# A change to a kernel

A Trainium2 kernel in raw Bass. Each change is traced through the code before it is run; then its result is given, and at the end why.

## The inputs

From the reference program:

~~~python
kernel_name = 'mk_flamingo_gated_d1_seqx_r8_52c833'
~~~

The reference program's inputs, by name, type and shape:

~~~text
x: float32 [64, 64, 256]
ctx_512: float32 [64, 64, 64]
g_xattn: float32 [1]
g_ffn: float32 [1]
L0_xattn_Wq: float32 [256, 256]
L0_xattn_Wkv_expand: float32 [512, 64]
L0_xattn_Wout: float32 [256, 256]
L0_ffn_W_up: float32 [1024, 256]
L0_ffn_b_up: float32 [1024]
L0_ffn_W_down: float32 [128, 1024]
L0_ffn_b_down: float32 [128]
L0_ffn_W_q: float32 [1024, 128]
L0_ffn_keys: float32 [8, 45, 2, 64]
L0_ffn_down_embed: float32 [2048, 128]
L0_ffn_up_embed: float32 [2048, 256]
~~~

## The kernel

This version passes the check below. Parts that the changes do not touch are left out, as marked.

~~~python
import concourse.bass as bass
from concourse import mybir
from contextlib import ExitStack
TOKENS, DM, CTX = 4096, 256, 64
SEQ, HEADS, HD = 64, 16, 16
DUP, DP = 1024, 128
RH, NK, K8 = 8, 45, 8
SLOTS = RH * K8
NE, R = 2048, 128
C = NE // R
TILE = 128
TILES = TOKENS // TILE
Q = TILE // 2
EPS = 1e-5
MASKED = -1e30
def flamingo_layer(nc, x, ctx_512, g_xattn, g_ffn, Wq, Wkv, Wout, W_up, b_up, W_down, b_down, W_r,
                   keys, down_embed, up_embed, out):
    F, H, U = mybir.dt.float32, mybir.dt.bfloat16, mybir.dt.uint32
    ALU, ACT, AX = mybir.AluOpType, mybir.ActivationFunctionType, mybir.AxisListType
    x_d = x.rearrange("b s d -> (b s) d").rearrange("(t p) d -> t p d", p=TILE)
    ctx_d = ctx_512.rearrange("b s d -> (b s) d").rearrange("(t p) d -> t p d", p=TILE)
    out_d = out.rearrange("b s d -> (b s) d").rearrange("(t p) d -> t p d", p=TILE)
    rows_d = nc.dram_tensor("expert_rows", (2, Q, 2, SLOTS), H, kind="Internal").ap()
    es = ExitStack()
    with es:
        def sb(name, shape, dt=F):
            return es.enter_context(nc.sbuf_tensor(name, shape, dt))
        def sem(name):
            return es.enter_context(nc.semaphore(name))
        ident = sb("ident", [128, 128])
# ... lines 31 to 44 left out
        WdT = sb("WdT", [128, DUP // 128, DP])
# ... lines 46 to 59 left out
        xn = sb("xn", [128, DM])
        xnT = sb("xnT", [128, 2, TILE])
        ctxT = sb("ctxT", [2 * CTX, 2, 2, SEQ])
        qT = sb("qT", [128, 2, TILE])
        k_diag = sb("k_diag", [128, 2, 2, 4, SEQ])
        v_diag = sb("v_diag", [128, 2, 8, 2, HD])
        smax = sb("smax", [128, HEADS])
        P = sb("P", [128, HEADS, SEQ])
        PT = sb("PT", [128, 8, TILE])
        up_act = sb("up_act", [128, 8, TILE])
        rsum = sb("rsum", [128, HEADS])
        rinv = sb("rinv", [128, HEADS])
        r_wide = sb("r_wide", [128, HEADS, HD])
        rT = sb("rT", [128, 2, TILE])
        oT = sb("oT", [128, 2, TILE])
        x1 = sb("x1", [128, 2, DM])
        xn2T = sb("xn2T", [128, 2, TILE])
        up_t = up_act
        hT = sb("hT", [DP, TILE])
        sims = sb("sims", [128, 2, 2 * RH, NK])
        z = sb("z", [R, 2, TILE, C])
        zl = sb("zl", [R, 2, TILE, C])
        zll = sb("zll", [R, 2, TILE, C], H)
        x1k = sb("x1k", [128, 2, DM])
        top = sb("top", [128, 2 * RH, K8])
        topi = sb("topi", [128, 2 * RH, K8], U)
# ... lines 86 to 117 left out
        banks = [es.enter_context(nc.psum_tensor(f"bank{i}", [128, 512], F)) for i in range(8)]
        bT, bD, bG0, bG1, bS0, bS1, bP0, bP1 = banks
        bG, bS, bP = (bG0, bG1), (bS0, bS1), (bP0, bP1)
        gather_banks, late_gather_banks = (bG0, bG1, bG0, bG1), (bS0, bS1, bP0, bP1)
        wq_n = P[:, 0:8, :].rearrange("p h k -> p (h k)").rearrange("p (a k) -> p a k", a=2)
        wo_n = up_act[:, 0:4, :].rearrange("p a t -> p (a t)").rearrange("p (a k) -> p a k", a=2)
        wkv_n = PT[:, 0:4, :].rearrange("p a (b k) -> p a b k", b=2)
        z_flat = [z[:, n, :, :].rearrange("p t c -> p (t c)") for n in range(2)]
        zl_flat = [zl[:, n, :, :].rearrange("p t c -> p (t c)") for n in range(2)]
        wup_n = z_flat[0].rearrange("p (a k) -> p a k", a=8)
        wdn_n = z_flat[1][:, 0:DUP]
        wr_n = zl_flat[1][:, 0:1024].rearrange("p (h n) -> p h n", h=8)
        keys_n = zl_flat[1][:, 1024:2048].rearrange("p (h n) -> p h n", h=8)
        de_n = zl_flat[0].rearrange("p (c d) -> p c d", c=C)
        keysT = z_flat[1][:, 1024:2048].rearrange("p (h n) -> p h n", h=8)[:, :, 0:NK]
        S = {n: sem(n) for n in (
            "wq_in wkv_in wo_in wup_in wdn_in router_in de_in ue_in small_in "
            "const_step ident_ok consts gate_done wT_pe wT_dve wT_act simw_pe simw_done "
            "x_in0 x_in1 ctx_in0 ctx_in1 stats stats2 eps_ok rstd_ok xn_ok xT_pe xT_sb ctxT_sb q_pe v_pe q_sb v_sb0 v_sb1 "
            "kdiag s_pe max0 max1 exp0 exp1 pt_pe0 pt_pe1 pt_sb0 pt_sb1 av_pe rinv_ok rw_ok rT_pe rT_sb o_ok "
            "wo_pe x1_ok lstats lstats2 leps_ok lrstd_ok xn2_ok x2T_pe x2T_sb "
            "up_pe0 up_pe1 pre0 pre1 tanh0 tanh1 act0 act1 hid_pe hid_sb sim_pe0 sim_pe1 sim_sb0 sim_sb1 "
            "z_pe0 z_pe1 z_pe2 z_pe3 z_sb0 z_sb1 z_sb2 z_sb3 "
            "zl_ok zll_ok x1k_ok top_v top_i rep_ok sums_ok best_v best_i b_ok ab_ok eq_ok pick_ok tree4 tree2 xy_ok "
            "e_ok rci_ok rh_ok rdup_ok dif_ok ex_ok exs_ok exr_ok p_ok sm_pe sm_ok rows_out "
            "rows_in0 rows_in1 hotrT0 hotrT1 hotr_in0 hotr_in1 hotc g_pe0 g_pe1 g_pe2 g_pe3 gm0 gm1 gm2 gm3 zs0 zs1 zs2 zs3 zp_ok zt_ok u_ok uh1 uh2 uh3 ul_ok "
            "uc0 uc1 uc2 w_pe0 w_pe1 w_pe2 w_pe3 w_sb0 w_sb1 w_sb2 w_sb3 out_pe y_ok y_out0 y_out1"
        ).split()}
        class Tile:
            def __init__(self, eng, t):
                self.eng, self.t, self.pair = eng, t, t // 2
            @property
            def last(self):
                return self.t == TILES - 1
            @property
            def late(self):
                return self.t >= TILES - 2
            def wait(self, name):
                self.eng.wait_ge(S[name], self.t + 1)
            def wait_dma(self, name, n=1):
                self.eng.wait_ge(S[name], 16 * n * (self.t + 1))
            def wait_dma_side(self, name):
                self.eng.wait_ge(S[name], 16 * (self.pair + 1))
            def free(self, name, n=1):
                if self.t > 0:
                    self.eng.wait_ge(S[name], n * self.t)
            def free2(self, name):
                if self.t > 1:
                    self.eng.wait_ge(S[name], self.t - 1)
            def free_dma_side(self, name):
                if self.pair > 0:
                    self.eng.wait_ge(S[name], 16 * self.pair)
        DEPTH = 5
        def one_turn(eng, turn, i):
            tiles = [Tile(eng, i - d) if 0 <= i - d < TILES else None for d in range(DEPTH)]
            turn(*tiles, (i - 1) % 2)
        def start(eng, turn, i):
            one_turn(eng, turn, i)
        def pipeline(eng, turn):
            def at(i):
                one_turn(eng, turn, i)
            for i in range(2, TILES + DEPTH - 1):
                at(i)
        def top_half(ap):
            return ap.bitcast(H)[:, :, 1::2]
# ... lines 183 to 202 left out
        WQ, WKV, WO, WUP, WDN, DE, KEYS = 0, 1, 2, range(3, 7), range(7, 9), range(9, 13), range(13, 15)
        BY_ACT = [WKV, *DE, *KEYS]
        def weights_bank(n):
            return bG[n % 2]
        def copy_weights(eng, n):
            _, _, srcs, dst, scale = groups[n]
            eng.wait_ge(S["wT_pe"], n + 1)
            rows, w = srcs[0].shape[1], srcs[0].shape[0]
            src = weights_bank(n)[0:rows, :].rearrange("p (a w) -> p a w", w=128)[:, 0:len(srcs), 0:w]
            if n in BY_ACT:
                nc.scalar.activation(dst, src, ACT.Copy, scale=scale).then_inc(S["wT_act"], 1)
            elif scale == 1.0:
                nc.vector.tensor_copy(dst, src).then_inc(S["wT_dve"], 1)
            else:
                nc.vector.tensor_scalar(dst, src, scale, None, ALU.mult).then_inc(S["wT_dve"], 1)
        block = es.enter_context(nc.Block())
        @block.sync
        def _(sp):
            def turn(L, A, Fw, B, Ct, side):
                if L:
# ... lines 223 to 225 left out
                    L.free2("xT_pe")
                    sp.dma_start(ct[:, ls, :, :], ctx_d[L.t:L.t + 1, :, :].rearrange("a p d -> p a d").to_broadcast([128, 2, CTX])).then_inc(S[f"ctx_in{ls}"], 16)
                if B:
                    B.wait("rh_ok")
                    for half in range(2):
                        sp.dma_start(rows_d[side, :, half, :], r_h[half * Q:half * Q + Q, :]).then_inc(S["rows_out"], 16)
                    B.wait_dma("rows_out", 2)
                    B.free("g_pe3")
# ... lines 234 to 257 left out
            start(sp, turn, 1)
            sp.dma_start(gates[:, 0:1], g_xattn.rearrange("(a b) -> a b", b=1).to_broadcast([128, 1])).then_inc(S["small_in"], 16)
            sp.dma_start(gates[:, 1:2], g_ffn.rearrange("(a b) -> a b", b=1).to_broadcast([128, 1])).then_inc(S["small_in"], 16)
            sp.dma_start(bup_sb[:, :], b_up.rearrange("(a p) -> p a", p=128), allow_slow_non_contiguous=True).then_inc(S["small_in"], 16)
            sp.dma_start(bdn_sb[:, :], b_down.rearrange("(p a) -> p a", a=1)).then_inc(S["small_in"], 16)
            sp.dma_start(wdn_n, W_down).then_inc(S["wdn_in"], 16)
# ... lines 264 to 274 left out
        def _(pool):
# ... lines 276 to 296 left out
            def step(ins):
                ins.then_inc(S["const_step"], 1)
                steps[0] += 1
                pool.wait_ge(S["const_step"], steps[0])
# ... lines 301 to 319 left out
            pool.wait_ge(S["ident_ok"], 1)
            nc.gpsimd.tensor_copy(ident_h[:, :], ident[:, :]).then_inc(S["consts"], 1)
            step(nc.gpsimd.memset(uc[:, :, :, :], 0.0))
            step(nc.gpsimd.iota(col_iota[:, :], pattern=[[1, C]], base=0, channel_multiplier=0, **small))
# ... lines 324 to 328 left out
        def _(act):
            def turn(L, A, Fw, B, Ct, side):
                def copy(dst, src, done, scale=1.0):
                    nc.scalar.activation(dst, src, ACT.Copy, scale=scale).then_inc(S[done], 1)
                def up_silu(n):
                    Fw.wait(f"up_pe{n}")
                    Fw.free("hid_pe")
                    for m in range(4):
                        c = 4 * n + m
                        last = nc.scalar.activation(up_act[:, c, :], bS[n][:, 128 * m:128 * m + 128], ACT.Silu,
                                                    bias=bup_sb[:, c:c + 1])
                    last.then_inc(S[f"act{n}"], 1)
                def up_bias(n):
                    Fw.wait(f"up_pe{n}")
                    Fw.wait("pt_pe1")
                    Fw.free("hid_pe")
                    pre, bank = up_pre_fill, bG[n]
                    for m in range(4):
                        c = 4 * n + m
                        last = nc.scalar.activation(pre[:, c, :], bank[:, 128 * m:128 * m + 128], ACT.Identity,
                                                    bias=bup_sb[:, c:c + 1])
                    last.then_inc(S[f"pre{n}"], 1)
                def up_tanh(n):
                    Fw.wait(f"pre{n}")
                    pre = up_pre_fill
                    nc.scalar.activation(up_t[:, 4 * n:4 * n + 4, :], pre[:, 4 * n:4 * n + 4, :], ACT.Tanh,
                                         scale=0.5).then_inc(S[f"tanh{n}"], 1)
                def values(odd):
                    rows = slice(odd * 64, odd * 64 + 64)
                    A.wait("v_pe")
                    A.free("rT_pe")
                    for s in range(2):
                        last = nc.scalar.activation(v_diag[rows, s, :, odd, :],
                                                    bP[s][rows, 0:DM].rearrange("k (h o d) -> k h o d", h=8, o=2)[:, :, odd, :], ACT.Copy)
                    last.then_inc(S[f"v_sb{odd}"], 1)
                def similarities(s):
                    Fw.free2("top_i")
                    Fw.wait(f"sim_pe{s}")
                    copy(sims[:, 1 - side, RH * s:RH * s + RH, :], bP[s][:, 0:RH * NK].rearrange("t (h k) -> t h k", h=RH), f"sim_sb{s}")
                def exps(half):
                    A.wait(f"max{half}")
                    A.free("rinv_ok")
                    for n in range(8):
                        h = 8 * (n // 4) + 4 * half + n % 4
                        last = nc.scalar.activation(P[:, h, :], bS[half][:, SEQ * n:SEQ * n + SEQ], ACT.Exp, bias=smax[:, h:h + 1],
                                                    accum_out=rsum[:, h:h + 1])
                    last.then_inc(S[f"exp{half}"], 1)
                def probs_T(n):
                    A.wait(f"pt_pe{n}")
                    A.free("rT_pe")
                    copy(PT[:, :, :].rearrange("p (a g j) t -> p g a j t", a=2, g=2)[:, n, :, :, :], bP[n][:, :].rearrange("p (a j t) -> p a j t", a=2, j=2), f"pt_sb{n}")
                def coef_copy(k):
                    Ct.wait(f"w_pe{k}")
                    if k == 0:
                        Ct.free("out_pe")
                    copy(coef[:, :, :, 16 * k:16 * k + 16], (bS if Ct.last else bG)[k % 2][:, :].rearrange("r (q h c) -> r c h q", q=16, h=2), f"w_sb{k}")
                def z_copy(n):
                    if n == 0:
                        Fw.free2("g_pe3")
                        Fw.free2("zll_ok")
                    Fw.wait(f"z_pe{n}")
                    copy(z[:, 1 - side, :, 4 * n:4 * n + 4], bS[n % 2][:, :].rearrange("r (c t) -> r t c", c=4), f"z_sb{n}")
                def repeat_top(T):
                    T.wait("top_i")
                    T.free("pick_ok")
                    copy(top_rep[:, :, :, :], topi[:, :, :].rearrange("p l a -> p a l").unsqueeze(3).to_broadcast([128, K8, 2 * RH, K8]), "rep_ok")
                def expert_exp(T):
                    T.wait("dif_ok")
                    T.free("p_ok")
                    nc.scalar.activation(ex[:, :, :], dif[:, :, :], ACT.Exp).then_inc(S["ex_ok"], 1)
# ... lines 399 to 410 left out
                if A:
# ... lines 412 to 416 left out
                    if not Fw:
                        act.wait_ge(S["consts"], 1)
                    for a in range(2):
                        for h in range(4):
                            last = nc.scalar.activation(k_diag[:, a, :, h, :], (bD, bT)[a][:, 384:512].rearrange("p (b k) -> p b k", b=2),
                                                        ACT.Copy, scale=head_of[:, h:h + 1])
                    last.then_inc(S["kdiag"], 1)
                if Fw and not Ct:
                    up_bias(0)
# ... lines 426 to 437 left out
                if A and not Fw:
                    act.wait_ge(S["small_in"], 64)
                    nc.scalar.activation(gates[:, :], gates[:, :], ACT.Tanh).then_inc(S["gate_done"], 1)
                    act.wait_ge(S["gate_done"], 1)
                    nc.scalar.activation(gates[:, 1:2], gates[:, 1:2], ACT.Copy, scale=0.5).then_inc(S["gate_done"], 1)
                if A:
                    exps(0)
# ... lines 445 to 448 left out
                    exps(1)
                if B and not B.last:
                    expert_exp(B)
                if Ct:
                    Ct.wait("zp_ok")
                    nc.scalar.activation(zt[:, :], zp[:, :], ACT.Tanh, scale=0.5).then_inc(S["zt_ok"], 1)
                if Fw:
                    Fw.wait("hid_pe")
                    Fw.free("z_pe3")
                    nc.scalar.activation(hT[:, :], bD[:, 0:TILE], ACT.Identity, bias=bdn_sb[:, 0:1],
                                         scale=1.0 if Ct else 0.5).then_inc(S["hid_sb"], 1)
                if A:
                    probs_T(0)
                    probs_T(1)
                    A.wait("rinv_ok")
                    A.free("rT_pe")
                    copy(r_wide[:, :, :], rinv[:, :].unsqueeze(2).to_broadcast([128, HEADS, HD]), "rw_ok")
                if Fw and Fw.t == 0:
                    for n in KEYS:
                        copy_weights(act, n)
                if Fw:
                    z_copy(0)
                    z_copy(1)
                if A:
                    A.wait("rT_pe")
                    A.free("o_ok")
                    copy(rT[:, :, :], bD[:, 256:512].rearrange("d (a q) -> d a q", a=2), "rT_sb")
                if A and not Fw:
                    for n in DE:
                        copy_weights(act, n)
                if Fw:
                    similarities(0)
                    similarities(1)
                    z_copy(2)
                if Ct:
                    coef_copy(0)
                    coef_copy(1)
                    coef_copy(2)
                if Ct:
                    coef_copy(3)
                if Fw:
                    z_copy(3)
                if B:
                    B.wait("sm_pe")
                    B.free2("hotc")
                    for half in range(2):
                        rows, cols = slice(half * 64, half * 64 + 64), slice(half * Q, half * Q + Q)
                        src = bT[rows, 256:512].rearrange("p (n t) -> p n t", n=2)
# ... lines 497 to 511 left out
        def _(dve):
            def turn(L, A, Fw, B, Ct, side):
# ... lines 514 to 527 left out
                def gathered_sum(k):
                    Ct.wait(f"gm{k}")
                    nc.vector.tensor_reduce(zs[:, 16 * k:16 * k + 16], picked[:, k % 2, :, :], AX.X, ALU.add).then_inc(S[f"zs{k}"], 1)
                def hot_T(part):
                    qs = slice(part * Q // 2, (part + 1) * Q // 2)
                    B.wait_dma(f"rows_in{part}")
                    nc.vector.tensor_scalar(hot_rT[:, qs, :], hot_rT[:, qs, :], p_iota[:, 0:1], None, ALU.is_equal).then_inc(S[f"hotrT{part}"], 1)
                def coef_parts(n):
                    Ct.wait(f"uh{n + 1}")
                    Ct.free("w_pe3")
                    for half in range(2):
                        rows = slice(64 * half, 64 * half + 64)
                        last = nc.vector.tensor_tensor(uc[rows, n, :, C * half:C * half + C].rearrange("s q (c b) -> s q c b", b=2),
                                                       hot_c[rows, :, :].rearrange("s q (c b) -> s q c b", b=2),
                                                       u_h[rows, n, :, :].unsqueeze(2).to_broadcast([64, Q, C // 2, 2]), ALU.mult)
                    last.then_inc(S[f"uc{n}"], 1)
                def scores_max(half):
                    A.wait("s_pe")
                    nc.vector.reduce_max(smax[:, :].rearrange("p (a g h) -> p g a h", a=2, g=2)[:, half, :, :],
                                         bS[half][:, :].rearrange("p (a h k) -> p a h k", a=2, h=4), AX.X,
                                         negate=True).then_inc(S[f"max{half}"], 1)
                def up_silu(n):
                    Fw.wait(f"tanh{n}")
                    nc.vector.scalar_tensor_tensor(up_act[:, 4 * n:4 * n + 4, :], up_t[:, 4 * n:4 * n + 4, :], 1.0,
                                                   up_pre_fill[:, 4 * n:4 * n + 4, :], ALU.add, ALU.mult).then_inc(S[f"act{n}"], 1)
                def best_keys():
                    Fw.wait("sim_sb1")
                    for l in range(2 * RH):
                        last = nc.vector.max(top[:, l, :], sims[:, 1 - side, l, :])
                    last.then_inc(S["top_v"], 1)
                    Fw.wait("top_v")
                    nc.vector.tensor_tensor(sums[:, :, :, :],
                                            top[:, 0:RH, :].unsqueeze(3).to_broadcast([128, RH, K8, K8]),
                                            top[:, RH:2 * RH, :].unsqueeze(2).to_broadcast([128, RH, K8, K8]), ALU.add).then_inc(S["sums_ok"], 1)
                def gates_of_slots():
                    B.wait("ex_ok")
# ... lines 564 to 567 left out
                    B.free("sm_pe")
                    nc.vector.tensor_copy(sm_in[:, 0, :, :], rc_i[:, 1:2, :].to_broadcast([128, 2, SLOTS])).then_inc(S["rdup_ok"], 1)
                    B.wait("exr_ok")
                    B.free("sm_pe")
# ... lines 572 to 588 left out
                def residual(T, xs):
                    T.wait("out_pe")
                    T.wait("x1k_ok")
                    nc.vector.scalar_tensor_tensor(x1k[:, xs, :], bG0[:, 0:DM], gates[:, 1:2], x1k[:, xs, :],
                                                   ALU.mult, ALU.add).then_inc(S["y_ok"], 1)
                def decode(T):
                    T.wait("best_i")
# ... lines 596 to 610 left out
                    nc.vector.tensor_tensor(eq[:, :, :], eq[:, :, :], top_rep[:, :, :, :].rearrange("p a l k -> p a (l k)"),
                                            ALU.mult).then_inc(S["pick_ok"], 1)
                    T.wait("pick_ok")
                    nc.vector.tensor_tensor(eq[:, 0:4, :], eq[:, 0:4, :], eq[:, 4:8, :], ALU.add).then_inc(S["tree4"], 1)
# ... lines 615 to 618 left out
                    T.wait("xy_ok")
                    nc.vector.scalar_tensor_tensor(e_i[:, :], xy[:, 0, :], float(NK), xy[:, 1, :], ALU.mult, ALU.add).then_inc(S["e_ok"], 1)
                    T.wait("e_ok")
                    nc.vector.tensor_scalar(rc_i[:, 0, :], e_i[:, :], R - 1, None, ALU.bitwise_and)
# ... lines 623 to 627 left out
                if Ct:
                    Ct.wait("sm_ok")
                    nc.vector.tensor_tensor(
                        hot_c[:, :, :].rearrange("s q (c b) -> s q c b", b=2),
                        c_sm[:, cs, :, :].unsqueeze(2).to_broadcast([128, Q, C // 2, 2]),
                        col_iota[:, :].rearrange("s (c b) -> s c b", b=2).unsqueeze(1).to_broadcast([128, Q, C // 2, 2]), ALU.is_equal).then_inc(S["hotc"], 1)
                if B and Ct and not B.last:
                    decode(B)
# ... lines 636 to 652 left out
                if Ct:
                    gathered_sum(0)
                    gathered(2)
                    gathered_sum(1)
                    gathered(3)
                    gathered_sum(2)
                    gathered_sum(3)
                    Ct.wait("zs3")
                    nc.vector.tensor_tensor(zp[:, :], zs[:, :], p_sm[:, cs, :], ALU.mult).then_inc(S["zp_ok"], 1)
                if A and not Fw:
                    for n in (WO, *WUP):
                        copy_weights(dve, n)
                if A:
                    A.wait("exp1")
                    A.free("rw_ok")
                    nc.vector.reciprocal(rinv[:, :], rsum[:, :]).then_inc(S["rinv_ok"], 1)
                if A and not Fw:
                    copy_weights(dve, WDN[0])
                if Ct:
                    Ct.wait("zt_ok")
                    nc.vector.scalar_tensor_tensor(u[:, :], zt[:, :], 1.0, zp[:, :], ALU.add, ALU.mult).then_inc(S["u_ok"], 1)
                if Ct:
                    Ct.wait("u_ok")
                    nc.vector.tensor_copy(u_h[:, 0, :, :], u[:, :].unsqueeze(2).to_broadcast([128, Q, 2])).then_inc(S["uh1"], 1)
                    Ct.wait("uh1")
                    nc.vector.tensor_tensor(u_l[:, :], u[:, :], u_h[:, 0, :, 0], ALU.subtract).then_inc(S["ul_ok"], 1)
                    Ct.wait("ul_ok")
                    nc.vector.tensor_copy(u_h[:, 1, :, :], u_l[:, :].unsqueeze(2).to_broadcast([128, Q, 2])).then_inc(S["uh2"], 1)
                if Ct:
                    Ct.wait("uh2")
                    nc.vector.tensor_tensor(u_h[:, 2, :, :], u_l[:, :].unsqueeze(2).to_broadcast([128, Q, 2]), u_h[:, 1, :, :], ALU.subtract).then_inc(S["uh3"], 1)
                    coef_parts(0)
                    coef_parts(1)
                    coef_parts(2)
                if A:
                    A.wait("rT_sb")
                    A.free("wo_pe")
                    nc.vector.tensor_tensor(oT[:, :, :], bD[:, 0:256].rearrange("d (a q) -> d a q", a=2), rT[:, :, :], ALU.mult).then_inc(S["o_ok"], 1)
                if A and not Fw:
                    copy_weights(dve, WDN[1])
                if Fw and Fw.t == 0:
                    dve.wait_ge(S["simw_pe"], 1)
                    for s in range(2):
                        last = nc.vector.tensor_copy(simW[:, s, :], bG[s][:, 0:RH * NK])
                    last.then_inc(S["simw_done"], 1)
                if Fw and Ct:
                    best_keys()
                if B:
                    gates_of_slots()
                if L:
# ... lines 703 to 713 left out
                if A:
# ... lines 715 to 718 left out
                    nc.vector.scalar_tensor_tensor(x1[:, side, :], bD[:, 0:DM], gates[:, 0:1], xt[:, side, :],
                                                   ALU.mult, ALU.add).then_inc(S["x1_ok"], 1)
                if A:
                    A.wait("x1_ok")
# ... lines 723 to 728 left out
                if L:
                    L.wait("rstd_ok")
                    L.free("xT_pe")
                    nc.vector.tensor_scalar(xn1[:, :], xt[:, 1 - side, :], mv[:, 0:1], rstd[:, 0:1], ALU.subtract, ALU.mult).then_inc(S["xn_ok"], 1)
                if A:
                    A.wait("lrstd_ok")
                    A.free("x2T_pe")
                    nc.vector.tensor_scalar(xn[:, :], x1[:, side, :], mvb[:, 0:1], rstdb[:, 0:1],
                                            ALU.subtract, ALU.mult).then_inc(S["xn2_ok"], 1)
                if Fw and not Ct:
                    best_keys()
# ... lines 740 to 756 left out
        def _(pe):
            mm = nc.tensor.matmul
            def transpose_weights(n):
                arrived, transfers, srcs, dst, scale = groups[n]
                pe.wait_ge(S[arrived], 16 * transfers)
                if n - 2 in BY_ACT:
                    pe.wait_ge(S["wT_act"], BY_ACT.index(n - 2) + 1)
                elif n >= 2:
                    pe.wait_ge(S["wT_dve"], n - 1 - sum(a < n - 2 for a in BY_ACT))
                for j, s in enumerate(srcs):
                    rows = s.shape[0]
                    last = nc.tensor.transpose(weights_bank(n)[0:s.shape[1], 128 * j:128 * j + rows], s, ident[0:rows, 0:rows])
                last.then_inc(S["wT_pe"], 1)
            def keys_by_queries():
                pe.wait_ge(S["wT_act"], 7)
                for h in range(RH):
                    for s in range(2):
                        rows = slice(64 * s, 64 * s + 64)
                        last = mm(bG[s][:, NK * h:NK * h + NK], wr_n[rows, h, :], keysT[rows, h, :], start=True, stop=True)
                last.then_inc(S["simw_pe"], 1)
            def turn(L, A, Fw, B, Ct, side):
                cs = 1 - side
                def gather(T, zs, k):
                    bank = (late_gather_banks if T.late else gather_banks)[k]
                    if k % 2 == 0:
                        T.wait(f"hotrT{k // 2}")
                    if k == 0:
                        T.wait("zll_ok")
                        if not T.late:
                            T.free("y_ok")
                    if T.last:
                        T.free(f"gm{k}")
                    elif T.late:
                        pe.wait_ge(S[("z_sb2", "z_sb3", "sim_sb0", "sim_sb1")[k]], TILES)
                    elif k >= 2:
                        T.wait(f"gm{k - 2}")
                    parts = [zz[:, zs, :, :].bitcast(H)[:, :, 1::2] for zz in (z, zl)] + [zll[:, zs, :, :]]
                    for q in range(16 * k, 16 * k + 16):
                        for n, part in enumerate(parts):
                            last = mm(bank[:, 32 * (q - 16 * k):32 * (q - 16 * k) + 32], hot_rT[:, q, :],
                                      part.rearrange("r (h q) c -> r h q c", h=2)[:, :, q, :], start=(n == 0), stop=(n == 2))
                    last.then_inc(S[f"g_pe{k}"], 1)
                def scatter(k):
                    if k == 0:
                        for n in range(3):
                            Ct.wait(f"uc{n}")
                    Ct.wait_dma(f"hotr_in{k // 2}")
                    bank = (bS if Ct.last else bG)[k % 2]
                    if k >= 2:
                        Ct.wait(f"w_sb{k - 2}")
                    elif Ct.last:
                        Ct.wait(f"gm{k}")
                    elif not Ct.late:
                        Ct.wait(f"gm{k + 2}")
                    elif k == 0:
                        Ct.free("y_ok")
                    for q in range(16 * k, 16 * k + 16):
                        for n in range(3):
                            last = mm(bank[:, 32 * (q - 16 * k):32 * (q - 16 * k) + 32], hot_r[:, q, :], uc[:, n, q, :],
                                      start=(n == 0), stop=(n == 2))
                    last.then_inc(S[f"w_pe{k}"], 1)
                def up(n):
                    Fw.wait("x2T_sb")
                    Fw.free(f"z_sb{2 + n}")
                    if Fw.t == 0:
                        pe.wait_ge(S["wT_dve"], 6)
                    bank = bS[n] if Ct else bG[n]
                    for m in range(4):
                        c = 4 * n + m
                        for k in range(2):
                            last = mm(bank[:, 128 * m:128 * m + 128], WupT[:, k, 128 * c:128 * c + 128], xn2T[:, k, :],
                                      start=(k == 0), stop=(k == 1))
                    last.then_inc(S[f"up_pe{n}"], 1)
                def scores():
                    A.wait("q_sb")
                    A.wait("kdiag")
                    for g in range(2):
                        rows = slice(64 * g, 64 * g + 64)
                        if Fw and Ct:
                            Fw.wait(f"act{g}")
                        elif Fw:
                            Fw.free(f"z_sb{2 + g}")
                        else:
                            pe.wait_ge(S["consts"], 1)
                        for s in range(2):
                            mm(bS[g][64 * s:64 * s + 64, :], ident_h[rows, rows], causal[rows, :, :].rearrange("p h k -> p (h k)"), start=True, stop=False)
                    for half in range(2):
                        for g in range(2):
                            rows = slice(64 * g, 64 * g + 64)
                            for s in range(2):
                                last = mm(bS[g][64 * s:64 * s + 64, 256 * half:256 * half + 256], qT[rows, half, 64 * s:64 * s + 64],
                                          k_diag[rows, half, s, :, :].rearrange("p h k -> p (h k)"), start=False, stop=half == 1)
                    last.then_inc(S["s_pe"], 1)
                def dense(n):
                    Fw.wait("hid_sb")
                    if n >= 2:
                        Fw.wait(f"z_sb{n - 2}")
                    elif A:
                        A.wait(f"exp{n}")
                    for m in range(4):
                        c = 4 * n + m
                        last = mm(bS[n % 2][:, 128 * m:128 * m + 128], deT[:, R * c:R * c + R], hT[:, :], start=True, stop=True)
                    last.then_inc(S[f"z_pe{n}"], 1)
                def similarity(s):
                    Fw.wait("hid_sb")
                    Fw.free(f"sim_sb{s}")
                    if A:
                        A.wait(f"pt_sb{s}")
                    mm(bP[s][:, 0:RH * NK], hT[:, :], simW[:, s, :], start=True, stop=True).then_inc(S[f"sim_pe{s}"], 1)
                def probs_T(n):
                    A.wait(f"exp{n}")
                    if n == 0:
                        A.wait("v_sb0")
                        A.wait("v_sb1")
                    if Fw:
                        Fw.free(f"sim_sb{n}")
                    for j in range(4):
                        hp = 4 * (j // 2) + 2 * n + j % 2
                        last = nc.tensor.transpose(bP[n][:, 128 * j:128 * j + 128],
                                                   P[:, 2 * hp:2 * hp + 2, :].rearrange("p h k -> p (h k)"), ident[:, :])
                    last.then_inc(S[f"pt_pe{n}"], 1)
                def inputs_T(T, ctx_side):
                    T.wait("xn_ok")
                    T.wait_dma_side(f"ctx_in{ctx_side}")
                    if B:
                        B.wait("sm_ok")
                    for k in range(2):
                        nc.tensor.transpose(bT[:, 128 * k:128 * k + 128], xn1[:, 128 * k:128 * k + 128], ident[:, :])
                    nc.tensor.transpose(bT[:, 256:384], ct[:, ctx_side, :, :].rearrange("p b d -> p (b d)"), ident[:, :]).then_inc(S["xT_pe"], 1)
                def normed_T():
                    A.wait("xn2_ok")
                    if not Fw:
                        pe.wait_ge(S["wT_act"], 5)
                    for k in range(2):
                        last = nc.tensor.transpose(bG1[:, 128 * k:128 * k + 128], xn[:, 128 * k:128 * k + 128], ident[:, :])
                    last.then_inc(S["x2T_pe"], 1)
                def output():
                    A.wait("o_ok")
                    if not Fw:
                        pe.wait_ge(S["wT_dve"], 2)
                    for k in range(2):
                        last = mm(bD[:, 0:DM], oT[:, k, :], WoT[:, k, :], start=(k == 0), stop=(k == 1))
                    last.then_inc(S["wo_pe"], 1)
                if A and not Fw:
                    inputs_T(A, side)
                if Fw and Ct:
                    up(0)
                if A:
                    A.wait("xT_sb")
                    A.wait("ctxT_sb")
                    A.free("x1_ok")
                    if not Fw:
                        pe.wait_ge(S["wT_dve"], 1)
                        pe.wait_ge(S["wT_act"], 1)
                    for m in range(2):
                        rows = slice(CTX * m, CTX * m + CTX)
# ... lines 913 to 932 left out
                    gather(Ct, cs, 0)
                if A:
                    scores()
                if Fw and not Ct:
                    up(1)
                if A and not Fw:
                    transpose_weights(WO)
                    for n in WUP[:2]:
                        transpose_weights(n)
                if Ct and not Ct.last:
                    for k in range(1, 4):
                        gather(Ct, cs, k)
                if A:
                    probs_T(0)
                if A and not Fw:
                    for n in WUP[2:]:
                        transpose_weights(n)
                if Fw:
                    if A:
                        A.wait("q_sb")
                    if Fw.t == 0:
                        pe.wait_ge(S["wT_dve"], 8)
                    for c in range(DUP // 128):
                        if c % 4 == 0:
                            Fw.wait(f"act{c // 4}")
                        last = mm(bD[:, 0:TILE], WdT[:, c, :], up_act[:, c, :], start=(c == 0), stop=(c == DUP // 128 - 1))
                    last.then_inc(S["hid_pe"], 1)
                if A:
                    probs_T(1)
                if A and not Fw:
                    transpose_weights(WDN[0])
                if Fw and Fw.t == 0:
                    pe.wait_ge(S["wT_act"], 5)
                    for n in KEYS:
                        transpose_weights(n)
                if Fw:
                    dense(0)
                    dense(1)
                if A:
                    A.wait("pt_sb0")
                    A.wait("pt_sb1")
                    A.wait("v_sb1")
                    A.wait("q_sb")
                    if Fw:
                        Fw.wait("hid_sb")
                    for a in range(2):
                        for s in range(2):
                            for j in range(4):
                                mm(bD[32 * j:32 * j + 32, 128 * a + 64 * s:128 * a + 64 * s + 64],
                                   v_diag[:, s, 4 * a + j, :, :].rearrange("p o d -> p (o d)"), PT[:, 4 * a + j, 64 * s:64 * s + 64], start=True, stop=True)
                    A.wait("rw_ok")
                    for a in range(2):
                        last = mm(bD[:, 256 + 128 * a:384 + 128 * a], r_wide[:, 8 * a:8 * a + 8, :].rearrange("q h d -> q (h d)"), ident[:, :],
                                  start=True, stop=True)
                    last.then_inc(S["rT_pe"], 1)
                if A and not Fw:
                    transpose_weights(WDN[1])
                if Fw and Fw.t == 0:
                    keys_by_queries()
                    output()
                    dense(2)
                    pe.wait_ge(S["simw_done"], 1)
                if Fw:
                    similarity(0)
                    similarity(1)
                if Fw and not Ct and Fw.t > 0:
                    output()
                if Fw and Fw.t > 0:
                    dense(2)
                if Ct:
                    scatter(0)
                    scatter(1)
                    scatter(2)
                if Ct:
                    scatter(3)
                if A and (Ct or not Fw):
                    output()
                if A and not Fw:
                    for n in DE:
                        transpose_weights(n)
                if Fw:
                    dense(3)
                if B:
                    B.wait("rdup_ok")
                    B.wait("p_ok")
                    for n in range(2):
                        last = nc.tensor.transpose(bT[:, 256 + 128 * n:384 + 128 * n], sm_in[:, n, :, :].rearrange("p a s -> p (a s)"), ident[:, :])
                    last.then_inc(S["sm_pe"], 1)
                if B and B.last:
                    for k in range(4):
                        gather(B, side, k)
                if Ct:
# ... lines 1025 to 1027 left out
                    if Ct.t == 0:
                        pe.wait_ge(S["ue_in"], 16)
                    for c in range(C):
                        if c == 3 * C // 4:
# ... lines 1032 to 1037 left out
                if not Ct:
                    normed_T()
                    if L:
                        inputs_T(L, 1 - side)
            pe.wait_ge(S["ident_ok"], 1)
            transpose_weights(WQ)
            transpose_weights(WKV)
            start(pe, turn, 1)
            pipeline(pe, turn)
_INS = ["x", "ctx_512", "g_xattn", "g_ffn", "L0_xattn_Wq", "L0_xattn_Wkv_expand", "L0_xattn_Wout", "L0_ffn_W_up",
        "L0_ffn_b_up", "L0_ffn_W_down", "L0_ffn_b_down", "L0_ffn_W_q", "L0_ffn_keys", "L0_ffn_down_embed",
        "L0_ffn_up_embed"]
def kernel(**inputs):
# ... lines 1051 to 1056 left out
    for name in _INS:
        a = _np.ascontiguousarray(inputs[name])
        arrays[f"in_{name}"] = a
        args.append(nc.dram_tensor(f"in_{name}", a.shape, _mybir.dt.from_np(a.dtype), kind="ExternalInput").ap())
    args.append(nc.dram_tensor("out", (64, 64, 256), _mybir.dt.float32, kind="ExternalOutput").ap())
# ... lines 1062 to 1065 left out
~~~

## The check

Each version is built for the chip and then run in the instruction-level simulator with its race detector on. The run must end, and the outputs must be finite and agree with the reference within bounds. A version can fail by a data race, a semaphore race, a deadlock, NaN or inf, wrong values, a read of memory that it has not written, or a refusal by the build. The simulator fills memory that was never written with NaN and refuses most reads of bytes that still belong to an earlier tile.

## Change 1, to the kernel above

~~~diff
--- before.py
+++ after.py
@@ -69,8 +69,6 @@
         up_act = sb("up_act", [128, 8, TILE])
         rsum = sb("rsum", [128, HEADS])
         rinv = sb("rinv", [128, HEADS])
-        r_wide = sb("r_wide", [128, HEADS, HD])
-        rT = sb("rT", [128, 2, TILE])
         oT = sb("oT", [128, 2, TILE])
         x1 = sb("x1", [128, 2, DM])
         xn2T = sb("xn2T", [128, 2, TILE])
@@ -134,7 +132,7 @@
             "wq_in wkv_in wo_in wup_in wdn_in router_in de_in ue_in small_in "
             "const_step ident_ok consts gate_done wT_pe wT_dve wT_act simw_pe simw_done "
             "x_in0 x_in1 ctx_in0 ctx_in1 stats stats2 eps_ok rstd_ok xn_ok xT_pe xT_sb ctxT_sb q_pe v_pe q_sb v_sb0 v_sb1 "
-            "kdiag s_pe max0 max1 exp0 exp1 pt_pe0 pt_pe1 pt_sb0 pt_sb1 av_pe rinv_ok rw_ok rT_pe rT_sb o_ok "
+            "kdiag s_pe max0 max1 exp0 exp1 pt_pe0 pt_pe1 pt_sb0 pt_sb1 av_pe rinv_ok pn0 pn1 o_ok "
             "wo_pe x1_ok lstats lstats2 leps_ok lrstd_ok xn2_ok x2T_pe x2T_sb "
             "up_pe0 up_pe1 pre0 pre1 tanh0 tanh1 act0 act1 hid_pe hid_sb sim_pe0 sim_pe1 sim_sb0 sim_sb1 "
             "z_pe0 z_pe1 z_pe2 z_pe3 z_sb0 z_sb1 z_sb2 z_sb3 "
@@ -356,7 +354,7 @@
                 def values(odd):
                     rows = slice(odd * 64, odd * 64 + 64)
                     A.wait("v_pe")
-                    A.free("rT_pe")
+                    A.free("av_pe")
                     for s in range(2):
                         last = nc.scalar.activation(v_diag[rows, s, :, odd, :],
                                                     bP[s][rows, 0:DM].rearrange("k (h o d) -> k h o d", h=8, o=2)[:, :, odd, :], ACT.Copy)
@@ -373,9 +371,14 @@
                         last = nc.scalar.activation(P[:, h, :], bS[half][:, SEQ * n:SEQ * n + SEQ], ACT.Exp, bias=smax[:, h:h + 1],
                                                     accum_out=rsum[:, h:h + 1])
                     last.then_inc(S[f"exp{half}"], 1)
+                def normed_probs(half):
+                    for n in range(8):
+                        h = 8 * (n // 4) + 4 * half + n % 4
+                        last = nc.scalar.activation(P[:, h, :], P[:, h, :], ACT.Copy, scale=rinv[:, h:h + 1])
+                    last.then_inc(S[f"pn{half}"], 1)
                 def probs_T(n):
                     A.wait(f"pt_pe{n}")
-                    A.free("rT_pe")
+                    A.free("av_pe")
                     copy(PT[:, :, :].rearrange("p (a g j) t -> p g a j t", a=2, g=2)[:, n, :, :, :], bP[n][:, :].rearrange("p (a j t) -> p a j t", a=2, j=2), f"pt_sb{n}")
                 def coef_copy(k):
                     Ct.wait(f"w_pe{k}")
@@ -458,25 +461,28 @@
                     nc.scalar.activation(hT[:, :], bD[:, 0:TILE], ACT.Identity, bias=bdn_sb[:, 0:1],
                                          scale=1.0 if Ct else 0.5).then_inc(S["hid_sb"], 1)
                 if A:
-                    probs_T(0)
-                    probs_T(1)
                     A.wait("rinv_ok")
-                    A.free("rT_pe")
-                    copy(r_wide[:, :, :], rinv[:, :].unsqueeze(2).to_broadcast([128, HEADS, HD]), "rw_ok")
+                    normed_probs(0)
+                    normed_probs(1)
                 if Fw and Fw.t == 0:
                     for n in KEYS:
                         copy_weights(act, n)
-                if Fw:
+                if Fw and Ct:
                     z_copy(0)
                     z_copy(1)
-                if A:
-                    A.wait("rT_pe")
-                    A.free("o_ok")
-                    copy(rT[:, :, :], bD[:, 256:512].rearrange("d (a q) -> d a q", a=2), "rT_sb")
+                    similarities(0)
+                    similarities(1)
+                    z_copy(2)
+                if A:
+                    probs_T(0)
+                    probs_T(1)
+                if Fw and not Ct:
+                    z_copy(0)
+                    z_copy(1)
                 if A and not Fw:
                     for n in DE:
                         copy_weights(act, n)
-                if Fw:
+                if Fw and not Ct:
                     similarities(0)
                     similarities(1)
                     z_copy(2)
@@ -664,7 +670,7 @@
                         copy_weights(dve, n)
                 if A:
                     A.wait("exp1")
-                    A.free("rw_ok")
+                    A.free("pn1")
                     nc.vector.reciprocal(rinv[:, :], rsum[:, :]).then_inc(S["rinv_ok"], 1)
                 if A and not Fw:
                     copy_weights(dve, WDN[0])
@@ -685,9 +691,9 @@
                     coef_parts(1)
                     coef_parts(2)
                 if A:
-                    A.wait("rT_sb")
+                    A.wait("av_pe")
                     A.free("wo_pe")
-                    nc.vector.tensor_tensor(oT[:, :, :], bD[:, 0:256].rearrange("d (a q) -> d a q", a=2), rT[:, :, :], ALU.mult).then_inc(S["o_ok"], 1)
+                    nc.vector.tensor_copy(oT[:, :, :], bD[:, 0:256].rearrange("d (a q) -> d a q", a=2)).then_inc(S["o_ok"], 1)
                 if A and not Fw:
                     copy_weights(dve, WDN[1])
                 if Fw and Fw.t == 0:
@@ -860,15 +866,20 @@
                 def similarity(s):
                     Fw.wait("hid_sb")
                     Fw.free(f"sim_sb{s}")
-                    if A:
+                    if A and Ct:
+                        A.wait("v_sb0")
+                        A.wait("v_sb1")
+                    elif A:
                         A.wait(f"pt_sb{s}")
                     mm(bP[s][:, 0:RH * NK], hT[:, :], simW[:, s, :], start=True, stop=True).then_inc(S[f"sim_pe{s}"], 1)
                 def probs_T(n):
-                    A.wait(f"exp{n}")
+                    A.wait(f"pn{n}")
                     if n == 0:
                         A.wait("v_sb0")
                         A.wait("v_sb1")
-                    if Fw:
+                    if Fw and Ct:
+                        Fw.wait(f"sim_sb{n}")
+                    elif Fw:
                         Fw.free(f"sim_sb{n}")
                     for j in range(4):
                         hp = 4 * (j // 2) + 2 * n + j % 2
@@ -890,6 +901,29 @@
                     for k in range(2):
                         last = nc.tensor.transpose(bG1[:, 128 * k:128 * k + 128], xn[:, 128 * k:128 * k + 128], ident[:, :])
                     last.then_inc(S["x2T_pe"], 1)
+                def hidden():
+                    if A:
+                        A.wait("q_sb")
+                    if Fw.t == 0:
+                        pe.wait_ge(S["wT_dve"], 8)
+                    for c in range(DUP // 128):
+                        if c % 4 == 0:
+                            Fw.wait(f"act{c // 4}")
+                        last = mm(bD[:, 0:TILE], WdT[:, c, :], up_act[:, c, :], start=(c == 0), stop=(c == DUP // 128 - 1))
+                    last.then_inc(S["hid_pe"], 1)
+                def attended():
+                    A.wait("pt_sb0")
+                    A.wait("pt_sb1")
+                    A.wait("v_sb1")
+                    A.wait("q_sb")
+                    if Fw:
+                        Fw.wait("hid_sb")
+                    for a in range(2):
+                        for s in range(2):
+                            for j in range(4):
+                                last = mm(bD[32 * j:32 * j + 32, 128 * a + 64 * s:128 * a + 64 * s + 64],
+                                   v_diag[:, s, 4 * a + j, :, :].rearrange("p o d -> p (o d)"), PT[:, 4 * a + j, 64 * s:64 * s + 64], start=True, stop=True)
+                    last.then_inc(S["av_pe"], 1)
                 def output():
                     A.wait("o_ok")
                     if not Fw:
@@ -942,22 +976,19 @@
                 if Ct and not Ct.last:
                     for k in range(1, 4):
                         gather(Ct, cs, k)
-                if A:
-                    probs_T(0)
+                if Fw:
+                    hidden()
+                if Fw and Ct:
+                    dense(0)
+                    dense(1)
+                    similarity(0)
+                    similarity(1)
+                    dense(2)
                 if A and not Fw:
                     for n in WUP[2:]:
                         transpose_weights(n)
-                if Fw:
-                    if A:
-                        A.wait("q_sb")
-                    if Fw.t == 0:
-                        pe.wait_ge(S["wT_dve"], 8)
-                    for c in range(DUP // 128):
-                        if c % 4 == 0:
-                            Fw.wait(f"act{c // 4}")
-                        last = mm(bD[:, 0:TILE], WdT[:, c, :], up_act[:, c, :], start=(c == 0), stop=(c == DUP // 128 - 1))
-                    last.then_inc(S["hid_pe"], 1)
-                if A:
+                if A:
+                    probs_T(0)
                     probs_T(1)
                 if A and not Fw:
                     transpose_weights(WDN[0])
@@ -965,26 +996,11 @@
                     pe.wait_ge(S["wT_act"], 5)
                     for n in KEYS:
                         transpose_weights(n)
-                if Fw:
+                if Fw and not Ct:
                     dense(0)
                     dense(1)
-                if A:
-                    A.wait("pt_sb0")
-                    A.wait("pt_sb1")
-                    A.wait("v_sb1")
-                    A.wait("q_sb")
-                    if Fw:
-                        Fw.wait("hid_sb")
-                    for a in range(2):
-                        for s in range(2):
-                            for j in range(4):
-                                mm(bD[32 * j:32 * j + 32, 128 * a + 64 * s:128 * a + 64 * s + 64],
-                                   v_diag[:, s, 4 * a + j, :, :].rearrange("p o d -> p (o d)"), PT[:, 4 * a + j, 64 * s:64 * s + 64], start=True, stop=True)
-                    A.wait("rw_ok")
-                    for a in range(2):
-                        last = mm(bD[:, 256 + 128 * a:384 + 128 * a], r_wide[:, 8 * a:8 * a + 8, :].rearrange("q h d -> q (h d)"), ident[:, :],
-                                  start=True, stop=True)
-                    last.then_inc(S["rT_pe"], 1)
+                if A and not Ct:
+                    attended()
                 if A and not Fw:
                     transpose_weights(WDN[1])
                 if Fw and Fw.t == 0:
@@ -992,18 +1008,19 @@
                     output()
                     dense(2)
                     pe.wait_ge(S["simw_done"], 1)
-                if Fw:
+                if Fw and not Ct:
                     similarity(0)
                     similarity(1)
-                if Fw and not Ct and Fw.t > 0:
-                    output()
-                if Fw and Fw.t > 0:
-                    dense(2)
+                    if Fw.t > 0:
+                        output()
+                        dense(2)
                 if Ct:
                     scatter(0)
                     scatter(1)
+                if A and Ct:
+                    attended()
+                if Ct:
                     scatter(2)
-                if Ct:
                     scatter(3)
                 if A and (Ct or not Fw):
                     output()
~~~

### Trace

1. Hunks in order.
- Buffers: `r_wide` and `rT` are dropped.
- Semaphores: `rw_ok`, `rT_pe` and `rT_sb` leave the list, `pn0` and `pn1` join, and `av_pe` was already listed.
- ACT `values` and `probs_T`: the free moves from `rT_pe` to `av_pe` (`v_diag`, `PT`).
- ACT `normed_probs` is new: `P` is scaled in place by `rinv`.
- ACT turn: normalisation goes right after `hT`. With Ct, `z_copy(0..2)` and `similarities` come before `probs_T`; without Ct they come after it. The `rT` copy goes.
- DVE: the reciprocal is freed by `pn1`. `oT` becomes a `tensor_copy` of bD after `av_pe`.
- PE `similarity` and `probs_T`: the order on bP0/bP1 is swapped when Ct exists.
- PE `hidden` and `attended` are factored out. The transposes into `rT` are gone and `av_pe` is incremented.
- PE turn: `hidden` comes before both `probs_T`. With Ct, dense(0,1), similarity(0,1) and dense(2) come before `probs_T`, and `attended` sits between scatter(1) and scatter(2).

2. Names. In the printed lines every `rT_pe`, `rw_ok` and `rT_sb` is replaced. `r_wide` and `rT` have no printed use left. Omitted lines cannot be checked for the old names. `av_pe` has one printed producer, the last matmul of `attended`, which runs once per A tile. PE matmuls complete in program order (the Trainium skill's TensorE page), so that one increment covers all 16 matmuls.

3. Is `normed_probs` ordered after `exps` on the same engine? The VectorE page warns that program order alone does not make a same-engine read after write safe. ACT waits `rinv_ok`. DVE increments that on a reciprocal issued after `A.wait("exp1")`, and `exp1` rides on the last exp. The eight exps of half 0 precede it on ACT's strict FIFO, and DVE already reads all of `rsum` behind that wait. The chain exp, reciprocal, scale closes the read. In place, each instruction reads and writes the identical 64 elements of one head. `ACT.Copy` with a `[128,1]` scale is the form `k_diag` already uses.

4. Do head halves agree? Half 0: `8*(n//4)+n%4` gives heads 0-3 and 8-11. PE `probs_T(0)` uses hp = 0, 1, 4, 5, so heads 0-3 and 8-11. Half 1 gives 4-7 and 12-15, and hp = 2, 3, 6, 7. `pn{n}` covers exactly what is read.

5. Overwrites. `rinv` for tile t waits `pn1 >= t`, so tile t-1's scaling is finished. `rsum` is held by `A.free("rinv_ok")`. `P` for tile t is overwritten by `exps` on ACT, which in the previous turn waited `pt_pe0` and `pt_pe1` inside its own `probs_T`; the PE reads are over. `PT` and `v_diag` wait `av_pe >= t`, after the matmuls that read them. All close.

6. Arithmetic. Rows of `P` are tokens, so scaling by `rinv[token, head]` before the transpose equals dividing the attended output by the row sum. `v_diag` and the output layout in bD[:, 0:256] are unchanged. `tensor_copy` into `oT` has shape [128,2,128] on both sides. The result is equal up to rounding.

7. bP with Ct, middle turn i=10 (A=9, Fw=8, B=7, Ct=6). V for tile 9 goes to bP, and `values` evacuates it. `similarity(s)` waits `v_sb0` and `v_sb1` at 10. ACT copies and increments `sim_sb{s}` to 9. `probs_T(n)` on PE waits `sim_sb{n}` >= 9, then ACT reads under `pt_sb`. What protects the next turn's V write from the `pt_sb` read, now the last bP access? PE's `attended` in turn 10 waits `pt_sb0` and `pt_sb1`, and the next V matmul is later on the same PE queue. Closed. The guard on the older `sim_sb` lies in omitted lines 913-932, but PE's own `Fw.wait("sim_sb{n}")` before `probs_T` covers it here too.

8. Crossing from turn 3 (no Ct) to turn 4: turn 3 keeps the old order, V, probs, similarity, so turn 4's V write meets the old hazard under the unchanged omitted guard. At turn 33 (Fw=31, A none, Ct=29) `similarity` waits only `free("sim_sb")`, 31. Tile 31's `pt_sb` reads were waited by `attended` in turn 32. `dense(0/1)` has no A; its `hid_sb` follows act0/act1, so the ACT reads of bS by `up_silu` are over.

9. bS and bD with Ct. dense(0/1) wait `exp0` and `exp1`, the last readers of the scores. dense(2) waits `z_sb0`, dense(3) waits `z_sb1`. `hidden` writes bD after `q_sb`, and `scores` earlier on PE waited `kdiag`, which reads bD[:,384:512]. `attended` waits `hid_sb` before touching bD; DVE reads after `av_pe`; `output` writes after `o_ok`. No two engines hold one bank. `hT` is overwritten after `z_pe3`, and dense(3) is still the last PE reader of it.

10. Is there a cycle with Ct? PE: gathers, hidden, dense 0/1, similarity, dense 2, probs_T, scatter 0/1, attended, scatter 2/3, output, dense 3. ACT: exps, `zt`, `hT`, normed, z_copy 0/1, similarities, z_copy 2, probs_T, coef_copy 0..3, z_copy 3. DVE: gathered sums, reciprocal, `u`, coef_parts, `oT`, best_keys, gates. `hT` needs `hid_pe`; normed needs `rinv_ok`, behind gathers PE has already issued; z_copy 0 needs dense 0; dense 2 needs z_copy 0; probs_T needs pn and sim_sb, both earlier on ACT; scatter 0 needs `uc`, which DVE makes before `oT`; attended needs `pt_sb`, before coef_copy; scatter 2 needs coef_copy 0, whose scatter 0 is past. No edge points backwards.

11. One new dependency: DVE's `oT` now waits behind scatter(0) and scatter(1), which wait `hotr_in0`. Could that DMA for Ct need DVE work after `oT` in the same turn? Its issue is in omitted SP lines. `gather(Ct)` already needs Ct's `hotrT` early in the turn, and `hot_T` runs as B, a turn earlier. The printed producers therefore precede it.

12. Turn 1 (A=0, no Fw). DVE copies WO and WUP before the reciprocal. PE could block if `probs_T(0)`, needing `pn0`, stood before `WUP[2:]`; the diff places WUP[2:] first. Then the reciprocal, pn, probs_T, WDN[0], ACT copies, attended, `oT`, WDN[1] and output follow in order. Closed.

13. Turn 2 (Fw=0, A=1). PE: hidden, probs_T, KEYS transposes, dense 0/1, attended, keys_by_queries, output, dense 2, similarity. ACT: hT, normed, KEYS copies, probs_T, z_copy 0/1, similarities. KEYS copies need the transposes, after probs_T, which needs only the earlier pn. attended needs `pt_sb`, after the KEYS copies. `simW` on DVE follows `oT`, and PE's keys_by_queries follows attended. No cycle. Turn 3 has the same order without KEYS, with output before dense 2, which waits `z_sb0` only.

14. Weighing: no fault appears. The riskiest access is next turn's V write into bP after the swapped probs_T; `A.wait("pt_sb0")` and `A.wait("pt_sb1")` in `attended` close it. Residual doubt lies in omitted lines that might name a removed semaphore, or in the SP order behind `hotr_in0`. The forecast is a pass.

Verdict before the run: it passes the check (chance of passing: 87 in 100).

### Result

The version passed the check. It also gave the right result on a Trainium2 chip.

## Why change 1 passed

A near version deadlocked:

~~~text
DeadlockException: Deadlock detected!
simulate(): machine quiescent with 30 timeline(s) still parked — deadlock:
  core 0 I-11257: parked on SemWait { wait: SyncWait { sync_type: semaphore, id: 147, ant_name: Some("pn0"), wait_mode: sem_ge_imm, wait_value: Some(1), wait_reg: None }, receive_overhead_ns: 12 }
  core 0 I-1171: parked on SemWait { wait: SyncWait { sync_type: semaphore, id: 146, ant_name: Some("rinv_ok"), wait_mode: sem_ge_imm, wait_value: Some(1), wait_reg: None }, receive_overhead_ns: 8 }
[cut]
~~~

From that version to this one:

~~~diff
--- before.py
+++ after.py
@@ -985,10 +985,9 @@
                     similarity(1)
                     dense(2)
-                if A:
-                    probs_T(0)
                 if A and not Fw:
                     for n in WUP[2:]:
                         transpose_weights(n)
                 if A:
+                    probs_T(0)
                     probs_T(1)
                 if A and not Fw:
~~~

The change makes PE's `probs_T` wait for `pn{n}`, a scale on ACT that needs `rinv_ok`. The place it could most easily have broken is turn 1, `if A and not Fw`, where weights are still being prepared.

There DVE runs `for n in (WO, *WUP): copy_weights(dve, n)` before the reciprocal that increments `rinv_ok`. `copy_weights` waits `wT_pe` at `n + 1`. `WUP` is groups 3 to 6, so `WUP[2:]` is 5 and 6. Before that loop PE has transposed WQ, WKV, WO and groups 3 and 4: `wT_pe` is 5, while group 5 needs 6.

The near version put `probs_T(0)` ahead of `WUP[2:]`. PE then waits `pn0`, ACT waits `rinv_ok`, and DVE waits for a transpose queued behind PE's wait. The message prints the first two: I-11257 parked on `pn0` at 1, I-1171 on `rinv_ok` at 1. DVE's park is cut, so it is likely `wT_pe` at 6.

Moving `probs_T(0)` below the `WUP[2:]` loop removes that edge. The old kernel could keep the earlier place because its `probs_T(0)` waited `exp0`, `v_sb0` and `v_sb1` there, not the reciprocal.

The rule comes from the code: a wait may not stand before work, on the same queue, that its own producer needs. The simulator run showed no cycle; the chip's right result was reported separately.

The trace in hindsight. The forecast was right, and step 12 decided it: it names `pn0`, the reciprocal behind the WUP copies, and the placement that the near version lacked.

Step 13 is false three times. "Turn 3 has the same order without KEYS": turn 2 runs `output()`, `dense(2)`, then similarity; turn 3 runs similarity, then `output()`, `dense(2)`. "Which waits `z_sb0` only": `dense(2)` also waits `hid_sb`. "Which needs only the earlier pn": PE's `probs_T(0)` also waits `v_sb0` and `v_sb1`. Step 8 has the same slip: at turn 33 `similarity` also waits `hid_sb`, not `free("sim_sb")` alone.

Step 11 closes on "The printed producers therefore precede it", but no producer of `hotr_in0` is printed; it rested on left-out lines, as did step 8's older guard and step 2's absence of the old names. The pass settles these for the simulated run. Step 14 named the bP write as riskiest; no run shown removes its guard.

To carry over. When an in-order queue gains a wait on a result made by other engines, trace that result's producers in the start-up turn too, and check that none needs work queued behind the wait, such as weight transposes.
